# Stacked graph network: graph convolution, gated recurrent updates, fused subgraph convolutions

A Trainium2 kernel in raw Bass, and a series of changes to it. Each change is traced through the code, then its result is given.

The kernel runs three stages over a batch of graphs: `run_a` handles four graphs per step, `run_b` alternates two streams of four graphs through `L` gated layers, and `run_c` handles sixteen graphs per step over five node groups. Each engine walks the same schedule in its own instruction stream, and named semaphores with computed counts order the engines against each other. In `run_b` each stream `s` owns four PSUM banks, `bank[4 * s]` to `bank[4 * s + 3]`, in which PE accumulates high and low parts of split operands. The scalar, vector and pool engines turn those sums into gates, new states and a normalised output, with `tails` naming finished items whose epilogue is still due. In `run_c` the banks hold the support, hidden and output products of the groups, and `YO` is double-buffered against the output DMAs through `c_out`.

## The inputs

The reference program's inputs, by name, type and shape:

~~~text
x: float32 [128, 128, 128]
adj: float32 [128, 128, 128]
nodemask: float32 [128, 128]
L0_gnn_W: float32 [128, 128]
L0_gnn_bias: float32 [128]
L0_gnn_prelu_a: float32 []
L1_gnn_weight: float32 [128, 128]
L1_gnn_bias: float32 [128]
L2_gnn_weight: float32 [5, 128, 128]
L2_gnn_w_ih: float32 [384, 128]
L2_gnn_w_hh: float32 [384, 128]
L2_gnn_b_ih: float32 [384]
L2_gnn_b_hh: float32 [384]
L3_gnn_W1: float32 [5, 128, 256]
L3_gnn_b1: float32 [5, 256]
L3_gnn_W2: float32 [5, 256, 128]
L3_gnn_b2: float32 [5, 128]
L3_gnn_fusion_w: float32 [5]
~~~

## The kernel

This version passes the check below. Parts that the changes do not touch are left out, as marked.

~~~python
from contextlib import ExitStack
import concourse.bass as bass
from concourse import mybir
ALU = mybir.AluOpType
ACT = mybir.ActivationFunctionType
F32 = mybir.dt.float32
F32R = mybir.dt.float32r
F16 = mybir.dt.float16
AX_X = mybir.AxisListType.X
P = 128
EPS = 1e-5
RUNS = [[(0, 25)], [(0, 9)], [(0, 1), (9, 6)], [(6, 3), (12, 3)], [(3, 3), (9, 3)]]
SIZES = [sum(n for _, n in runs) for runs in RUNS]
OFFS = [sum(SIZES[:g]) for g in range(len(SIZES))]
SLOTS = sum(SIZES)
NODES = SIZES[0]
NG = len(RUNS)
SQ = [n * n for n in SIZES]
SQ_OFFS = [sum(SQ[:g]) for g in range(NG)]
def graph_stack_kernel(nc, x, adj, nodemask, w0, bias0, prelu_a, w1, bias1, gw, w_ih, w_hh,
                       b_ih, b_hh, l3_w1, l3_b1, l3_w2, l3_b2, fusion_w, out):
    B, N, D = x.shape
    L = gw.shape[0]
    G4 = 4
    STEPS_A = B // G4
    ITERS = B // (2 * G4)
    GC = 16
    STEPS_C = B // GC
    PAIRS = GC // 2
    QUADS = GC // G4
    QN = G4 * NODES
    ADDED = SLOTS - NODES
    ON_POOL = 8
    ON_ACT = GC - ON_POOL
    GATE = 3 * D
    HC = l3_w1.shape[2] // P
    CS = GC * SLOTS
    SMALL = 6 + NG + NG * HC
    assert N == P and D == P
    an_dram = nc.dram_tensor("an_dram", (B, sum(SQ)), F32, kind="Internal").ap()
    adj_nm = adj.rearrange("s n m -> n s m")
# ... lines 42 to 44 left out
    with ctx:
        def sem(name):
            return ctx.enter_context(nc.semaphore(name))
        def sb(name, shape, dt=F32, scope=ctx):
            return scope.enter_context(nc.sbuf_tensor(name, shape, dt))
# ... lines 50 to 72 left out
        psum = ctx.enter_context(nc.psum_tensor("psum", [P, 8 * 512], F32))
# ... lines 74 to 88 left out
        ADJ = [sb(f"adj{i}", [P, G4 * N], scope=sa) for i in range(4)]
        X0 = [sb(f"x0_{i}", [P, G4 * D], scope=sa) for i in range(4)]
        ADJT = [sb(f"adjT{i}", [P, G4 * N], scope=sa) for i in range(4)]
# ... lines 92 to 94 left out
        UP = sb("up", [P, G4 * D], scope=sa)
        UN = sb("un", [P, G4 * D], scope=sa)
# ... lines 97 to 114 left out
        ADJR = [sb(f"adjr{s}", [P, G4 * N]) for s in range(2)]
        X3Q = [X2S[0], X2S[1], ADJR[0], ADJR[1]]
        assert QUADS * D == G4 * D and N == D
        YB = [sb(f"yb{s}", [P, G4 * D]) for s in range(2)]
        STB = [sb(f"stb{s}", [P, G4 * 6]) for s in range(2)]
        MVB = [sb(f"mvb{s}", [P, G4 * 2]) for s in range(2)]
        VEB = [sb(f"veb{s}", [P, G4]) for s in range(2)]
        RSB = [sb(f"rsb{s}", [P, G4]) for s in range(2)]
        sbb = ExitStack()
        A16 = [sb(f"a16_{s}", [P, G4 * N], F16, scope=sbb) for s in range(2)]
        HT = [sb(f"ht{s}", [P, G4 * N], scope=sbb) for s in range(2)]
        HT_HI = [sb(f"hth{s}", [P, G4 * N], F32R, scope=sbb) for s in range(2)]
        HT_LO = [sb(f"htl{s}", [P, G4 * N], F32R, scope=sbb) for s in range(2)]
        PT_HI = [sb(f"pth{s}", [P, G4 * N], F32R, scope=sbb) for s in range(2)]
        PT_LO = [sb(f"ptl{s}", [P, G4 * N], F32R, scope=sbb) for s in range(2)]
        HN_HI = [sb(f"hnh{s}", [P, G4 * D], F16, scope=sbb) for s in range(2)]
        HN_LO = [sb(f"hnl{s}", [P, G4 * D], F16, scope=sbb) for s in range(2)]
        RT = [sb(f"rt{s}", [P, G4 * N], scope=sbb) for s in range(2)]
        ZW = [sb(f"zw{s}", [P, G4 * N], scope=sbb) for s in range(2)]
        ZH = [sb(f"zh{s}", [P, G4 * N], scope=sbb) for s in range(2)]
        sbb.close()
        SP_T = sb("sp_t", [P, CS])
        HID = [sb(f"hid{c}", [P, CS]) for c in range(HC)]
        TT = sb("tt", [P, CS])
        TN = sb("tn", [P, PAIRS * P])
        OT = sb("ot", [P, GC * NODES])
        OA = sb("oa", [P, GC * ADDED])
        YO = sb("yo", [P, 2 * GC * D])
        STC = sb("stc", [P, GC * 6])
        MVC = sb("mvc", [P, 2 * GC * 2])
        VEC = sb("vec", [P, GC])
        RSC = sb("rsc", [P, 2 * GC])
        NMC = sb("nmc", [P, 2 * GC])
        XQ = [sb(f"xq{i}", [P, QUADS * D]) for i in range(2)]
        STQ = sb("stq", [P, QUADS * 6])
        MVQ = sb("mvq", [P, QUADS * 2])
        VEQ = sb("veq", [P, QUADS])
        RSQ = sb("rsq", [P, QUADS])
# ... lines 153 to 184 left out
        def sem2(name):
            return [sem(f"{name}{s}") for s in range(2)]
# ... lines 187 to 212 left out
        def steps_a(role):
            last_lag = 5
            total = STEPS_A + last_lag
            def peeled(k):
                role(k, k % 4, lambda lag: 0 <= k - lag < STEPS_A)
            return peeled, total
        def run_a(eng, role):
            peeled, total = steps_a(role)
            for k in range(8):
                peeled(k)
            with eng.Fori(2, STEPS_A // 4) as j:
                for m in range(4):
                    role(j * 4 + m, m, lambda lag: True)
            for k in range(STEPS_A, total):
                peeled(k)
        items = [(s, l) for l in range(L) for s in range(2)]
        def run_b(eng, half_step):
            n = len(items)
            def item(i, it):
                at = it + i // n
                if isinstance(at, int) and not 0 <= at < ITERS:
                    return None
                return (*items[i % n], at)
            def half(j, it):
                tails = [t if t and t[1] == L - 1 else None for t in (item(j - d, it) for d in (2, 3, 4, 5))]
                half_step(item(j, it), item(j - 1, it), item(j + 1, it), tails)
            def body(it):
                for j in range(n):
                    half(j, it)
            half(-1, 0)
            body(0)
            with eng.Fori(1, ITERS - 1) as it:
                body(it)
            body(ITERS - 1)
            for j in range(5):
                half(n + j, ITERS - 1)
        def run_c(step):
            for k in range(STEPS_C + 2):
                step(k, lambda lag: 0 <= k - lag < STEPS_C)
        def wait_apart(eng, signal, value):
            eng.wait_ge(w_ident, 2)
            eng.wait_ge(signal, value)
        def slots(t, g):
            return t.rearrange("p (s c) -> p s c", c=SLOTS)[:, :, OFFS[g]:OFFS[g] + SIZES[g]]
        def slots2(lo, g):
            two = psum[:, lo * 512:(lo + 2) * 512].rearrange("p (b x) -> p b x", b=2)[:, :, 0:GC // 2 * SLOTS]
            return two.rearrange("p b (s c) -> p b s c", c=SLOTS)[:, :, :, OFFS[g]:OFFS[g] + SIZES[g]]
        def by_group(lo, g):
            second = 0 < g < NG - 1
            c = GC * (OFFS[g] - NODES) if second else GC * NODES if g else 0
            return bank[lo + second][:, c:c + GC * SIZES[g]]
        def grp(t, g):
            return t[:, GC * OFFS[g]:GC * (OFFS[g] + SIZES[g])]
        def per_graph(ap, g):
            return ap.rearrange("p (s n) -> p s n", n=SIZES[g])
        def cols(t, i):
            return t[:, i * P:(i + 1) * P]
        def v4(t):
            return t.rearrange("p (s d) -> p s d", s=G4)
        @block.sync
        def _(sp):
# ... lines 274 to 290 left out
            def load_a(k, m, has):
                if not has(0):
                    return
                if not (isinstance(k, int) and k < 4):
                    sp.wait_ge(a_xu, k - 3)
                sp.dma_start(v4(ADJ[m][:, :]), adj_nm[:, bass.ds(k * G4, G4), :]).then_inc(a_ld[m], 16)
                sp.dma_start(v4(X0[m][:, :]), x_nm[:, bass.ds(k * G4, G4), :]).then_inc(a_ld[m], 16)
            for k in range(4):
                load_a(k, k, lambda lag: True)
            sp.dma_start(adj25[:, :].rearrange("s (i j) -> s i j", i=NODES),
                         adj[:, 0:NODES, 0:NODES]).then_inc(w_ld_a25, 16)
            sp.dma_start(fw[:, :], fusion_w.partition_broadcast(P)).then_inc(w_ld_fw, 16)
            sp.dma_start(v1[:, :].rearrange("p (g e) -> p g e", g=NG),
# ... lines 304 to 309 left out
            def load_b(s, it):
                if not (isinstance(it, int) and it == 0):
                    sp.wait_ge(b_t0[s], it)
                    sp.wait_ge(b_hnl[s], L * it - (L - 1))
                    sp.wait_ge(b_a16[s], it)
                q = it * 2 + s
                sp.dma_start(X2S[s][:, :], x2[:, bass.ds(q * G4 * D, G4 * D)]).then_inc(b_ldx[s], 16)
                sp.dma_start(v4(ADJR[s][:, :]), adj_nm[:, bass.ds(q * G4, G4), :]).then_inc(b_lda[s], 16)
            sp.wait_ge(w_v, W_AN)
            sp.dma_start(an_dram, anT[:, :]).then_inc(an_st, 16)
# ... lines 320 to 343 left out
            def load_c(k):
                for s in range(2):
                    sp.wait_ge(b_x3[s], (k + 1) * G4 * GC // (2 * G4))
                xv = x2[0:NODES, k * GC * D:(k + 1) * GC * D].rearrange("p (q t d) -> p q t d", t=G4, d=D)
                for t in range(G4):
                    sp.dma_start(X3Q[k % 4][t * NODES:(t + 1) * NODES, :].rearrange("p (q d) -> p q d", d=D),
                                 xv[:, :, t, :]).then_inc(c_ldx[k % 4], 16)
# ... lines 351 to 357 left out
            for k in range(STEPS_C + 2):
# ... lines 359 to 367 left out
                if 1 <= k <= STEPS_C:
# ... lines 369 to 371 left out
                    sp.dma_start(out_nm[NODES:N, (k - 1) * GC:k * GC, :],
                                 YO[NODES:N, h * GC * D:(h + 1) * GC * D].rearrange("p (s d) -> p s d", s=GC))\
                      .then_inc(c_out[h], 16)
            for i in range(2):
                sp.wait_ge(c_out[i], 16 * (STEPS_C // 2))
                sp.wait_ge(c_outq[i], 16 * G4 * (STEPS_C // 2))
        @block.gpsimd
        def _(pool):
            nc.gpsimd.memset(ident[:, :], 0.0).then_inc(w_ident, 1)
            pool.wait_ge(w_ident, 1)
            nc.gpsimd.affine_select(out=ident[:, :], in_=ident[:, :], compare_op=ALU.not_equal, fill=1.0,
                                    base=0, pattern=[[-1, P]], channel_multiplier=1).then_inc(w_ident, 1)
            nc.gpsimd.memset(half[:, :], -0.5).then_inc(w_consts, 1)
            nc.gpsimd.memset(half53[:, :], -0.5).then_inc(w_consts, 1)
            nc.gpsimd.memset(eps[:, :], EPS).then_inc(w_consts, 1)
            nc.gpsimd.memset(minus[:, :], -1.0).then_inc(w_consts, 1)
            nc.gpsimd.memset(ones_k[:, :].bitcast(F32), 1.0).then_inc(w_zero, 1)
            for i in range(2):
                nc.gpsimd.memset(bias_kn[i][:, :].bitcast(F32), 0.0).then_inc(w_zero, 1)
            pool.wait_ge(w_consts, 4)
            pool.wait_ge(w_v, W_DEG)
            nc.gpsimd.tensor_tensor(dinv[:, :], deg[:, :], half53[:, :], ALU.pow).then_inc(w_pow, 1)
            def rstd(mv, ve, rs, n, s_mv, at, s_ve, s_rs):
                pool.wait_ge(s_mv, at)
                nc.gpsimd.tensor_tensor(ve[:, :], mv.rearrange("p (s t) -> p s t", t=2)[:, :, 1],
                                        eps[:, 0:n], ALU.add).then_inc(s_ve, 1)
                pool.wait_ge(s_ve, at)
                nc.gpsimd.tensor_tensor(rs, ve[:, :], half[:, 0:n], ALU.pow).then_inc(s_rs, 1)
            def step_a(k, m, has):
                p = m % 2
                if has(1):
                    pool.wait_ge(a_up, k)
                    if has(3):
                        pool.wait_ge(a_x1, k - 2)
                    nc.gpsimd.tensor_tensor(WS0[(m - 1) % 2][:, :], UP[:, :], X0[(m - 1) % 4][:, :], ALU.add)\
                      .then_inc(a_xu, 1)
                if has(2):
                    rstd(MV0[p][:, :], VE0, RS0[p][:, :], G4, a_mv0, k - 1, a_ve0, a_rs0)
                if has(4):
                    rstd(MV1[p][:, :], VE1, RS1[p][:, :], G4, a_mv1, k - 3, a_ve1, a_rs1)
                    nc.gpsimd.tensor_tensor(NM1[p][:, :], MV1[p][:, 0:2 * G4:2], minus[:, 0:G4], ALU.mult)\
                      .then_inc(a_nmn, 1)
                    pool.wait_ge(a_rs1, k - 3)
                    pool.wait_ge(a_nmn, k - 3)
                    nc.gpsimd.tensor_tensor(NM1[p][:, :], NM1[p][:, :], RS1[p][:, :], ALU.mult)\
                      .then_inc(a_nm1, 1)
            run_a(pool, step_a)
            pool.wait_ge(a_x2, STEPS_A)
            for h in range(2):
                w = B // 2 * SLOTS
                nc.gpsimd.memset(n2[:, h * w:(h + 1) * w], 0.0).then_inc(n2_zero, 1)
                nc.gpsimd.memset(m2[:, h * w:(h + 1) * w], 0.0).then_inc(n2_zero, 1)
            def half_b(cur, prev, nxt, tails):
                if cur:
                    s, l, it = cur
                    n1 = it * L + l + 1
                    pool.wait_ge(b_hth[s], n1)
                    if l == 0:
                        pool.wait_ge(b_h0[s], it + 1)
                    nc.gpsimd.tensor_tensor(HT_LO[s][:, :], HT[s][:, :], HT_HI[s][:, :].bitcast(F32),
                                            ALU.subtract).then_inc(b_htl[s], 1)
                if prev:
                    s, l, it = prev
                    n1 = it * L + l + 1
                    pool.wait_ge(b_z[s], n1)
                    nc.gpsimd.tensor_tensor(ZH[s][:, :], ZW[s][:, :], HT[s][:, :], ALU.mult)\
                      .then_inc(b_zh[s], 1)
                if tails[0]:
                    s, l, it = tails[0]
                    q = it * 2 + s
                    wait_apart(pool, b_ye[s], it + 1)
                    nc.gpsimd.tensor_tensor(v4(YB[s][:, :]), v4(YB[s][:, :]),
                                            maskT[:, bass.ds(q * G4, G4)].unsqueeze(2).to_broadcast([P, G4, D]),
                                            ALU.mult).then_inc(b_ym[s], 1)
                    wait_apart(pool, b_ym[s], it + 1)
                    nc.gpsimd.tensor_tensor(YB[s][:, :], YB[s][:, :], x2[:, bass.ds(q * G4 * D, G4 * D)],
                                            ALU.add).then_inc(b_y[s], 1)
                if tails[2]:
                    s, l, it = tails[2]
                    rstd(MVB[s][:, :], VEB[s], RSB[s][:, :], G4, b_mv[s], it + 1, b_ve[s], b_rs[s])
            run_b(pool, half_b)
            def step_c(k, has):
                if has(1):
                    wait_apart(pool, c_rs, k)
                    if k >= 3:
                        pool.wait_ge(c_out[(k + 1) % 2], 16 * ((k - 1) // 2))
                    c0, c1 = (k + 1) % 2 * GC + ON_ACT, (k + 1) % 2 * GC + GC
                    yo = YO[:, c0 * D:c1 * D].rearrange("p (s d) -> p s d", d=D)
                    x3 = x2[:, ((k - 1) * GC + ON_ACT) * D:k * GC * D].rearrange("p (s d) -> p s d", d=D)
                    nc.gpsimd.tensor_tensor(yo, x3, MVC[:, 2 * c0:2 * c1:2].unsqueeze(2).to_broadcast([P, ON_POOL, D]),
                                            ALU.subtract).then_inc(c_dev, 1)
                    pool.wait_ge(c_dev, k)
                    nc.gpsimd.tensor_tensor(yo, yo, RSC[:, c0:c1].unsqueeze(2).to_broadcast([P, ON_POOL, D]),
                                            ALU.mult).then_inc(c_yop, 1)
                if has(2):
                    pool.wait_ge(c_mvq, k - 1)
                    nc.gpsimd.tensor_tensor(VEQ[0:QN, :], MVQ[0:QN, 1:2 * QUADS:2], eps[0:QN, 0:QUADS], ALU.add)\
                      .then_inc(c_veq, 1)
                    pool.wait_ge(c_veq, k - 1)
                    nc.gpsimd.tensor_tensor(RSQ[0:QN, :], VEQ[0:QN, :], half[0:QN, 0:QUADS], ALU.pow)\
                      .then_inc(c_rsq, 1)
                if has(0):
                    if k >= 2:
                        pool.wait_ge(c_yoh, 2 * (k - 1))
                        pool.wait_ge(c_yop, k - 1)
                    h = k % 2
                    rstd(MVC[:, h * GC * 2:(h + 1) * GC * 2], VEC, RSC[:, h * GC:(h + 1) * GC], GC,
                         c_mv, k + 1, c_ve, c_rs)
            run_c(step_c)
        @block.scalar
        def _(act):
            act.wait_ge(w_tr, 1)
            nc.scalar.activation(maskT[:, :], bank[5][:, 0:P], ACT.Copy).then_inc(w_ev, 1)
            nc.scalar.activation(wT[:, 0:3 * P], bank[6][:, 0:3 * P], ACT.Copy).then_inc(w_ev, 1)
            nc.scalar.activation(wT[:, 3 * P:7 * P], bank[4][:, :], ACT.Copy).then_inc(w_ev, 1)
            nc.scalar.activation(wT[:, 7 * P:8 * P], bank[5][:, P:2 * P], ACT.Copy).then_inc(w_ev, 1)
            nc.scalar.activation(smallT[:, :], bank[5][:, 2 * P:2 * P + SMALL], ACT.Copy).then_inc(w_ev, 1)
            nc.scalar.activation(wh_hi[:, :], bank[7][:, 0:3 * P], ACT.Copy).then_inc(w_hi, 1)
            for l in range(L):
                act.wait_ge(w_prod, l + 1)
# ... lines 492 to 496 left out
            def step_a(k, m, has):
# ... lines 498 to 502 left out
                if has(0):
                    act.wait_ge(a_tadj, k + 1)
                    if has(4):
                        act.wait_ge(a_y1, k - 3)
                    nc.scalar.activation(ADJT[m][:, :], bank[0][:, :], ACT.Copy).then_inc(a_adjT, 1)
                if has(3):
                    act.wait_ge(a_y1, k - 2)
                    nc.scalar.activation(YT1[:, :], bank[3][:, :], ACT.Copy).then_inc(a_yT1, 1)
                if has(1):
                    if has(2):
                        act.wait_ge(a_w0, k - 1)
                    nc.scalar.activation(UN[:, :], bank[2][:, :], ACT.Relu, scale=-1.0).then_inc(a_un, 1)
                if has(0):
                    act.wait_ge(a_y0, k + 1)
                    nc.scalar.activation(YT0[:, :], bank[1][:, :], ACT.Copy).then_inc(a_yT0, 1)
                if has(5):
                    wait_apart(act, a_nm1, k - 4)
                    p = (m - 5) % 2
                    for i in range(G4):
                        last = nc.scalar.activation(x2[:, bass.ds(((k - 5) * G4 + i) * D, D)],
                                                    cols(WS1[p], i), ACT.Identity,
                                                    bias=NM1[p][:, i:i + 1], scale=RS1[p][:, i:i + 1])
                    last.then_inc(a_x2, 1)
            run_a(act, step_a)
            def half_b(cur, prev, nxt, tails):
                if tails[0]:
                    s, l, it = tails[0]
                    act.wait_ge(b_tp[s], it * L + L)
                    nc.scalar.activation(YB[s][:, :], bank[4 * s][:, :], ACT.Copy).then_inc(b_ye[s], 1)
                if prev:
                    s, l, it = prev
                    act.wait_ge(b_Z[s], it * L + l + 1)
                    nc.scalar.activation(ZW[s][:, :], bank[4 * s + 1][:, :], ACT.Sigmoid,
                                         bias=brz[:, 1:2]).then_inc(b_z[s], 1)
                if cur:
                    s, l, it = cur
                    act.wait_ge(b_at[s], it * L + l + 1)
                    nc.scalar.activation(PT_HI[s][:, :], bank[4 * s + 3][:, :], ACT.Copy)\
                      .then_inc(b_ph[s], 1)
                if prev:
                    s, l, it = prev
                    act.wait_ge(b_t2[s], it * L + l + 1)
                    nc.scalar.activation(bank[4 * s + 2][:, :], RT[s][:, :], ACT.Tanh, bias=nbn[:, 0:1], scale=-1.0)\
                      .then_inc(b_n[s], 1)
                if cur:
                    s, l, it = cur
                    act.wait_ge(b_R[s], it * L + l + 1)
                    nc.scalar.activation(RT[s][:, :], bank[4 * s][:, :], ACT.Sigmoid,
                                         bias=brz[:, 0:1]).then_inc(b_r[s], 1)
                if nxt:
                    s, l, it = nxt
                    if l == 0:
                        act.wait_ge(b_ldx[s], 16 * it + 16)
                        if not (isinstance(it, int) and it == 0):
                            act.wait_ge(b_at[s], it * L)
                        nc.scalar.activation(HN_HI[s][:, :], X2S[s][:, :], ACT.Copy).then_inc(b_hnh[s], 1)
                        act.wait_ge(b_t0[s], it + 1)
                        nc.scalar.activation(HT_HI[s][:, :], bank[4 * s + 2][:, :], ACT.Copy)\
                          .then_inc(b_hth[s], 1)
                        if not (isinstance(it, int) and it == 0):
                            act.wait_ge(b_tp[s], it * L)
                        nc.scalar.activation(HT[s][:, :], bank[4 * s + 2][:, :], ACT.Copy).then_inc(b_h0[s], 1)
                    else:
                        act.wait_ge(b_h[s], it * L + l)
                        nc.scalar.activation(HT_HI[s][:, :], HT[s][:, :], ACT.Copy).then_inc(b_hth[s], 1)
                        act.wait_ge(b_tp[s], it * L + l)
                        nc.scalar.activation(HN_HI[s][:, :], bank[4 * s][:, :], ACT.Copy)\
                          .then_inc(b_hnh[s], 1)
            act.wait_ge(w_v, W_BRZ)
            act.wait_ge(a_x2, STEPS_A)
            run_b(act, half_b)
            def apply_c(k, some):
                h = k % 2
                for i in some:
                    c = h * GC + i
                    last = nc.scalar.activation(YO[:, c * D:(c + 1) * D],
                                                x2[:, (k * GC + i) * D:(k * GC + i + 1) * D],
                                                ACT.Identity, bias=NMC[:, c:c + 1], scale=RSC[:, c:c + 1])
                last.then_inc(c_yoh, 1)
            def step_c(k, has):
                if has(1):
                    wait_apart(act, c_nm, k)
                    if k >= 3:
                        act.wait_ge(c_out[(k + 1) % 2], 16 * ((k - 1) // 2))
                    apply_c(k - 1, range(ON_ACT // 2))
                if has(0):
                    act.wait_ge(c_s, k + 1)
                    nc.scalar.activation(SP_T[:, :].rearrange("p (b x) -> p b x", b=2),
                                         psum[:, 2 * 512:4 * 512].rearrange("p (b x) -> p b x", b=2)[:, :, 0:CS // 2],
                                         ACT.Copy).then_inc(c_st, 1)
                if has(1):
                    act.wait_ge(c_n, k)
                    nc.scalar.activation(TN[0:2 * SLOTS, :], psum[0:2 * SLOTS, 6 * 512:8 * 512], ACT.Copy)\
                      .then_inc(c_tn, 1)
                if has(0):
                    act.wait_ge(c_h[0], k + 1)
                    for g in range(NG):
                        last = nc.scalar.activation(grp(HID[0], g), by_group(0, g), ACT.Relu,
                                                    bias=b1T[:, g * HC:g * HC + 1])
                    last.then_inc(c_rh[0], 1)
                if has(1):
                    act.wait_ge(c_o, k)
                    ov = OT[:, :].rearrange("p (b s c) -> p b s c", b=2, c=NODES)
                    oa = OA[:, :].rearrange("p (b s c) -> p b s c", b=2, c=ADDED)
                    for g in range(NG):
                        c = OFFS[g] - NODES
                        nc.scalar.activation(oa[:, :, :, c:c + SIZES[g]] if g else ov, slots2(2, g), ACT.Relu,
                                             bias=nwb2[:, g:g + 1], scale=nw[:, g:g + 1]).then_inc(c_ro, 1)
                    apply_c(k - 1, range(ON_ACT // 2, ON_ACT))
                if has(0):
                    act.wait_ge(c_t, k + 1)
                    for g in TT_ON_ACT:
                        last = nc.scalar.activation(slots(TT[:, :], g), per_graph(by_group(4, g), g), ACT.Copy)
                    last.then_inc(c_tt, 1)
            for s in range(2):
                act.wait_ge(b_tp[s], ITERS * L)
            run_c(step_c)
        @block.vector
        def _(dve):
            def norm(tile, st, mv, n, s_in, at, s_bs, s_mv):
                wait_apart(dve, s_in, at)
                for i in range(n):
                    last = nc.vector.bn_stats(st[:, 6 * i:6 * i + 6], tile[:, i * D:(i + 1) * D])
                last.then_inc(s_bs, 1)
                wait_apart(dve, s_bs, at)
                for i in range(n):
                    last = nc.vector.bn_aggr(mv[:, 2 * i:2 * i + 2], st[:, 6 * i:6 * i + 6])
                last.then_inc(s_mv, 1)
            def apply(dst, tile, mv, rs, n, s_rs, at, s_out):
                dve.wait_ge(s_rs, at)
                for i in range(n):
                    last = nc.vector.tensor_scalar(dst(i), tile[:, i * D:(i + 1) * D], mv[:, 2 * i:2 * i + 1],
                                                   rs[:, i:i + 1], ALU.subtract, ALU.mult)
                last.then_inc(s_out, 1)
# ... lines 637 to 645 left out
            dve.wait_ge(w_zero, 3)
            nc.vector.tensor_scalar(nalpha[:, :], alpha[:, :], -1.0, None, ALU.mult).then_inc(w_bias, 1)
            for i in range(2):
                nc.vector.tensor_copy(bias_hi[i][32:33, :], bias_in[i][32:33, :]).then_inc(w_bias_hi, 1)
# ... lines 650 to 658 left out
            def link(ins):
                count[0] += 1
                ins.then_inc(w_v, 1)
                dve.wait_ge(w_v, count[0])
# ... lines 663 to 709 left out
            def step_a(k, m, has):
                if has(1):
                    dve.wait_ge(a_un, k)
                    dve.wait_ge(a_xu, k)
                    nc.vector.scalar_tensor_tensor(WS0[(m - 1) % 2][:, :], UN[:, :], nalpha[:, 0:1],
                                                   WS0[(m - 1) % 2][:, :], ALU.mult, ALU.add).then_inc(a_w0, 1)
                if has(2):
                    p = m % 2
# ... lines 718 to 731 left out
            run_a(dve, step_a)
            def half_b(cur, prev, nxt, tails):
                if nxt and nxt[1] == 0:
                    s, l, it = nxt
                    dve.wait_ge(b_lda[s], 16 * it + 16)
                    if not (isinstance(it, int) and it == 0):
                        dve.wait_ge(b_at[s], it * L)
                    nc.vector.tensor_scalar(A16[s][:, :], ADJR[s][:, :], 0.0, None, ALU.not_equal)\
                      .then_inc(b_a16[s], 1)
# ... lines 741 to 797 left out
            def step_c(k, has):
# ... lines 799 to 848 left out
                if has(1):
# ... lines 850 to 852 left out
                    for done, (n0, cnt, at) in enumerate(ADDS):
                        if done == ADDS_FREE:
                            dve.wait_ge(c_add, (k - 1) * len(ADDS) + done)
                        nc.vector.tensor_tensor(ov[:, :, n0:n0 + cnt], ov[:, :, n0:n0 + cnt],
                                                oa[:, :, at:at + cnt], ALU.add).then_inc(c_add, 1)
                if has(0):
                    dve.wait_ge(c_t, k + 1)
# ... lines 860 to 864 left out
        def _(pe):
# ... lines 866 to 883 left out
            pe.wait_ge(w_bias, 5)
            def four(dst, lhs, rhs, signal, bias=None):
                if bias is not None:
                    mm(dst[:, :], ones_k[:, :], bias[:, :], start=True, stop=False)
                for i in range(G4):
                    last = mm(cols(dst, i), lhs(i), rhs(i), start=bias is None, stop=bias is None or i == G4 - 1)
                last.then_inc(signal, 1)
# ... lines 891 to 917 left out
            def support(k):
                pe.wait_ge(c_ldx[k % 4], 16 * G4 * (k // 4 + 1))
                w4 = G4 * SLOTS
                for q in range(QUADS):
                    c = q % 2 * w4
                    last = mm(bank[2 + q // 2][:, c:c + w4], X3Q[k % 4][0:QN, q * D:(q + 1) * D],
                              m2[0:QN, (k * QUADS + q) * w4:(k * QUADS + q + 1) * w4], start=True, stop=True)
                last.then_inc(c_s, 1)
            def hi_passes(dst, w_h, w_l, col, h, start):
                mm(dst[:, :], w_h[:, col:col + P], h[:, :], start=start, stop=False)
                mm(dst[:, :], w_l[:, col:col + P], h[:, :], start=False, stop=False)
            def lo_pass(dst, w_h, col, lo, stop):
                return mm(dst[:, :], w_h[:, col:col + P], lo[:, :], start=False, stop=stop)
            def start(s, it):
                pe.wait_ge(b_ldx[s], 16 * it + 16)
                if not (isinstance(it, int) and it == 0):
                    pe.wait_ge(b_h[s], it * L)
                for i in range(G4):
                    last = nc.tensor.transpose(cols(bank[4 * s + 2], i), cols(X2S[s], i), ident[:, :])
                last.then_inc(b_t0[s], 1)
            def half_b(cur, prev, nxt, tails):
                if cur:
                    s, l, it = cur
                    n0 = it * L + l
                    n1 = n0 + 1
                    first = isinstance(n0, int) and n0 == 0
                    g = l * GATE
                    b_r0, b_z1, b_n2, b_m3 = bank[4 * s:4 * s + 4]
                    pe.wait_ge(b_hth[s], n1)
                    if not first:
                        pe.wait_ge(b_z[s], n0)
                    hi_passes(b_z1, wh_hi, wh_lo, P, HT_HI[s], True)
                    if l == 0:
                        pe.wait_ge(b_a16[s], it + 1)
                    if not first:
                        pe.wait_ge(b_t2[s], n0)
                    pe.wait_ge(b_hnh[s], n1)
                    for i in range(G4):
                        mm(cols(b_m3, i), cols(HN_HI[s], i), cols(A16[s], i), start=i == 0, stop=False,
                           skip_group_check=True)
                    pe.wait_ge(b_hnl[s], n1)
                    for i in range(G4):
                        last = mm(cols(b_m3, i), cols(HN_LO[s], i), cols(A16[s], i), start=False, stop=i == G4 - 1,
                                  skip_group_check=True)
                    last.then_inc(b_at[s], 1)
                    if l == 0:
                        pe.wait_ge(b_h0[s], it + 1)
                    hi_passes(b_n2, wh_hi, wh_lo, 2 * P, HT_HI[s], True)
                    if l == 0 and not first:
                        pe.wait_ge(b_ye[s], it)
                    hi_passes(b_r0, wh_hi, wh_lo, 0, HT_HI[s], True)
                    pe.wait_ge(b_ph[s], n1)
                    hi_passes(b_r0, wx_hi, wx_lo, g, PT_HI[s], False)
                    pe.wait_ge(b_htl[s], n1)
                    lo_pass(b_r0, wh_hi, 0, HT_LO[s], False)
                    pe.wait_ge(b_pl[s], n1)
                    lo_pass(b_r0, wx_hi, g, PT_LO[s], True).then_inc(b_R[s], 1)
                    lo_pass(b_z1, wh_hi, P, HT_LO[s], False)
                    hi_passes(b_m3, wx_hi, wx_lo, g + 2 * P, PT_HI[s], True)
                    lo_pass(b_n2, wh_hi, 2 * P, HT_LO[s], True).then_inc(b_hn[s], 1)
                if nxt and nxt[1] == 0:
                    start(nxt[0], nxt[2])
                if prev:
                    s, l, it = prev
                    if not cur:
                        pe.wait_ge(l3_ld, 16 * L3_LOADS)
                        pe.wait_ge(b_h[0], ITERS * L)
                        pe.wait_ge(b_t2[0], ITERS * L)
                        support(0)
                    pe.wait_ge(b_h[s], it * L + l + 1)
                    for i in range(G4):
                        last = nc.tensor.transpose(cols(bank[4 * s], i), cols(HT[s], i), ident[:, :])
                    last.then_inc(b_tp[s], 1)
                if cur:
                    s, l, it = cur
                    hi_passes(b_z1, wx_hi, wx_lo, g + P, PT_HI[s], False)
                    lo_pass(b_m3, wx_hi, g + 2 * P, PT_LO[s], True).then_inc(b_I[s], 1)
                    lo_pass(b_z1, wx_hi, g + P, PT_LO[s], True).then_inc(b_Z[s], 1)
            pe.wait_ge(a_x2, STEPS_A)
            run_b(pe, half_b)
            def step_c(k, has):
                if has(2):
                    pe.wait_ge(c_add, (k - 1) * len(ADDS))
                    for q in range(QUADS):
                        last = nc.tensor.transpose(bank[0][0:QN, q * P:(q + 1) * P], OT[:, q * QN:(q + 1) * QN],
                                                   ident[:, :])
                    last.then_inc(c_f, 1)
                if has(0) and has(1):
                    if k >= 2:
                        pe.wait_ge(c_ro, NG * (k - 1))
                    support(k)
                if has(1):
                    pe.wait_ge(c_tt, k)
                    pe.wait_ge(c_tts, k)
                    for i in range(PAIRS):
                        last = nc.tensor.transpose(psum[0:W2, 6 * 512 + i * P:6 * 512 + (i + 1) * P],
                                                   TT[:, i * W2:(i + 1) * W2], ident[:, :])
                    last.then_inc(c_n, 1)
                def hid(c, lo):
                    for g in range(NG):
                        last = mm(by_group(lo, g), v1[:, (g * HC + c) * P:(g * HC + c + 1) * P],
                                  slots(SP_T[:, :], g), start=True, stop=True)
                    last.then_inc(c_h[c], 1)
                if has(0):
                    pe.wait_ge(c_st, k + 1)
                    if k == 0:
                        pe.wait_ge(b_ye[0], ITERS)
                        pe.wait_ge(b_z[0], ITERS * L)
                    if has(2):
                        pe.wait_ge(c_xq, k - 1)
                    hid(0, 0)
                if has(1):
                    pe.wait_ge(c_tn, k)
                    for i in range(PAIRS):
                        c = i % (PAIRS // 2) * W2
                        last = mm(bank[2 + i // (PAIRS // 2)][:, c:c + W2], TN[0:W2, i * P:(i + 1) * P],
                                  n2[0:W2, ((k - 1) * PAIRS + i) * W2:((k - 1) * PAIRS + i + 1) * W2],
                                  start=True, stop=True)
                    last.then_inc(c_o, 1)
                if has(0):
                    if k == 0:
                        pe.wait_ge(b_h[1], ITERS * L)
                        pe.wait_ge(b_t2[1], ITERS * L)
                    hid(1, 6)
                    if k == 0:
                        pe.wait_ge(b_ye[1], ITERS)
                        pe.wait_ge(b_z[1], ITERS * L)
                    for c in range(HC):
                        pe.wait_ge(c_rh[c], k + 1)
                        for g in range(NG):
                            last = mm(by_group(4, g), v2[:, (g * HC + c) * P:(g * HC + c + 1) * P],
                                      grp(HID[c], g), start=c == 0 and g < 2, stop=c == HC - 1 and g >= NG - 2,
                                      skip_group_check=True)
                    last.then_inc(c_t, 1)
            run_c(step_c)
W_BRZ, W_FMX, W_DEG, W_AN, W_ALL = 2, 4, 9, 13, 16
ADDS = [(0, 9, 0), (9, 6, 10), (0, 1, 9), (6, 3, 16), (12, 3, 19), (3, 3, 22), (9, 3, 25)]
ADDS_FREE = 2
TT_ON_ACT, TT_ON_DVE = (0, 4), (1, 2, 3)
L3_LOADS = 4 * sum(len(r) for r in RUNS) + 2 * NG
_INS = ['x', 'adj', 'nodemask', 'L0_gnn_W', 'L0_gnn_bias', 'L0_gnn_prelu_a', 'L1_gnn_weight', 'L1_gnn_bias',
        'L2_gnn_weight', 'L2_gnn_w_ih', 'L2_gnn_w_hh', 'L2_gnn_b_ih', 'L2_gnn_b_hh', 'L3_gnn_W1', 'L3_gnn_b1',
        'L3_gnn_W2', 'L3_gnn_b2', 'L3_gnn_fusion_w']
def kernel(**inputs):
    import numpy as _np
    import concourse.bacc as _bacc
    from concourse import mybir as _mybir
    from concourse.bass_utils import run_bass_kernel_spmd as _run
    nc = _bacc.Bacc("TRN2", target_bir_lowering=False, num_devices=1)
    arrays, args = {}, []
    for name in _INS:
# ... lines 1069 to 1072 left out
        args.append(nc.dram_tensor(f"in_{name}_dram", a.shape, _mybir.dt.from_np(a.dtype), kind="ExternalInput").ap())
    shape = tuple(inputs['x'].shape)
    args.append(nc.dram_tensor("out_0_dram", shape, _mybir.dt.float32, kind="ExternalOutput").ap())
# ... lines 1076 to 1079 left out
~~~

## The check

Each version is built for the chip and then run in the instruction-level simulator with its race detector on. The run must end, and the outputs must be finite and agree with the reference within bounds. A version can fail by a data race (a PSUM bank conflict among them), a semaphore race, a deadlock, NaN or inf, wrong values, a read of memory that it has not written, or a refusal by the build. The simulator fills memory that was never written with NaN and refuses most reads of bytes that still belong to an earlier tile.

## Change 1, to the kernel above

~~~diff
--- before.py
+++ after.py
@@ -1046,7 +1046,7 @@
                         pe.wait_ge(c_rh[c], k + 1)
                         for g in range(NG):
                             last = mm(by_group(4, g), v2[:, (g * HC + c) * P:(g * HC + c + 1) * P],
-                                      grp(HID[c], g), start=c == 0 and g < 2, stop=c == HC - 1 and g >= NG - 2,
+                                      grp(HID[c], g), start=c == 0 and g < 2, stop=c == HC - 1 and g in (0, NG - 1),
                                       skip_group_check=True)
                     last.then_inc(c_t, 1)
             run_c(step_c)
~~~

The change gives the stop flag of the last `v2` pass in the `c_t` stage to groups 0 and `NG - 1`, where groups `NG - 2` and `NG - 1` had it. Two things are to be checked: whether group `NG - 1` still accumulates correctly in `bank[4]` after group 0's stop there, and whether groups 1 to 3 in `bank[5]` can be read after `c_t` with the flags they carry.

`by_group(4, g)` puts group 0 at columns 0 to 399 of `bank[4]` and group `NG - 1` at 400 to 495. `start=c == 0 and g < 2` gives each bank one start per step: group 0's in `bank[4]`, group 1's in `bank[5]`. The Trainium skill (PSUM — Partial Sum Buffer) states that the start flag clears written-bits, over the whole bank in the quadrants written, and that the stop flag has no observable effect. At `c == 0` group 4 therefore finds clear bits, overwrites and sets them. At later `c` it finds them set and adds, whether or not group 0 carried a stop.

Groups 1 to 3 fill columns 0 to 351 of `bank[5]`, and none now carries a stop. Their readers come after `c_t`, as `dve.wait_ge(c_t, k + 1)` shows. `last.then_inc(c_t, 1)` hangs on the final matmul, group 4 of the last `c`. Matmuls complete in program order, so every pass has landed. Hardware allows a synchronised read of an open accumulation group, these matmuls carry `skip_group_check=True`, and the next step's group 1 start clears the bits again.

Verdict: it passes the check.

Result: the version passed the check.

## Change 2, to the kernel above

~~~diff
--- before.py
+++ after.py
@@ -559,15 +559,21 @@
                         act.wait_ge(b_t0[s], it + 1)
                         nc.scalar.activation(HT_HI[s][:, :], bank[4 * s + 2][:, :], ACT.Copy)\
                           .then_inc(b_hth[s], 1)
-                        if not (isinstance(it, int) and it == 0):
-                            act.wait_ge(b_tp[s], it * L)
-                        nc.scalar.activation(HT[s][:, :], bank[4 * s + 2][:, :], ACT.Copy).then_inc(b_h0[s], 1)
                     else:
                         act.wait_ge(b_h[s], it * L + l)
                         nc.scalar.activation(HT_HI[s][:, :], HT[s][:, :], ACT.Copy).then_inc(b_hth[s], 1)
                         act.wait_ge(b_tp[s], it * L + l)
                         nc.scalar.activation(HN_HI[s][:, :], bank[4 * s][:, :], ACT.Copy)\
                           .then_inc(b_hnh[s], 1)
+                if tails[1]:
+                    s, l, it = tails[1]
+                    act.wait_ge(b_tp[s], it * L + L)
+                    nc.scalar.activation(YB[s][:, :], bank[4 * s][:, :], ACT.Copy).then_inc(b_ye[s], 1)
+                if nxt and nxt[1] == 0:
+                    s, l, it = nxt
+                    if not (isinstance(it, int) and it == 0):
+                        act.wait_ge(b_tp[s], it * L)
+                    nc.scalar.activation(HT[s][:, :], bank[4 * s + 2][:, :], ACT.Copy).then_inc(b_h0[s], 1)
             act.wait_ge(w_v, W_BRZ)
             act.wait_ge(a_x2, STEPS_A)
             run_b(act, half_b)
@@ -583,7 +589,7 @@
                 if has(1):
                     wait_apart(act, c_nm, k)
                     if k >= 3:
-                        act.wait_ge(c_out[(k + 1) % 2], 16 * ((k - 1) // 2))
+                        act.wait_ge(c_out[(k + 1) % 2], 32 * ((k - 1) // 2))
                     apply_c(k - 1, range(ON_ACT // 2))
                 if has(0):
                     act.wait_ge(c_s, k + 1)
~~~

The change gives the scalar engine a second copy into `YB`, under `tails[1]`, issues the `HT` copy after it, and multiplies by 32 in that engine's `c_out` wait. Two things are to be checked: whether `act` can reach the `b_ye[s]` signal before any wait of its own that depends on it, and whether `c_out` can reach the new value before step `k` writes `YO`.

The first hunk adds a `YB[s]` copy under `tails[1]`; the copy under `tails[0]` lies in no hunk and remains. It still signals `b_ye[s]` at the top of its half, so `pe.wait_ge(b_ye[s], it)` does not hold `act`. Stream 0's last layer reaches `tails[1]` at half 1 of the next trip, where `nxt` is layer 1 of stream 0. There `act` copies `bank[0]` into `HN_HI[0]`, signals `b_hnh[0]`, and then reads `bank[0]` again for `YB[0]`.

What `b_hnh[0]` releases runs beside that extra read. In `half_b` PE awaits `b_ye[s]` only at `l == 0`. For layer 1, the signals of `act` that it awaits before `hi_passes(b_r0, ...)` writes `bank[0]` are `b_hth`, `b_z` and `b_hnh`, all made before the extra read. Two engines on one bank and quadrant collide, reads included.

`c_out[h]` gains 16 per stored chunk. At `k == 3` the value 32 needs the store of the very chunk this step writes. That second fault lies in `run_c`, which `act` enters after `run_b`.

Verdict: it fails with a data race.

Result: the version failed with a data race.

~~~text
PsumBankConflict: PSUM bank conflict (core 0): DVE READ(psum) and the earlier Activation READ(psum) both use PSUM bank 0, partitions 0-31, and nothing orders them: the earlier instruction is Activation instruction #379 and engine DVE is only synchronized with Activation instructions through #378. Two engines may not access one 2048-byte PSUM bank within the same 32-partition quadrant at the same time, reads included and whether or not their bytes overlap (here partitions 0-127 on Activation and 0-127 on DVE): the bank is one single-ported RAM per partition and the hardware does not arbitrate. On trn2 the NEFF runs to completion and NRT reports TRAINIUM_NC_ERROR_TYPE_PSUM_COLLISION (NRT_EXEC_COMPLETED_WITH_ERR, code 1004), a colliding read can return corrupted data and a colliding Activation or DVE write is mostly dropped; measured for every pairing of a PE write, an Activation read or write and a DVE read or write in one block, clean across quadrants and across banks. Order the two with a semaphore wait, or put them on different banks. (neuron-cc's scheduler fences such pairs, in a pass concourse does not run; Tile serializes the accesses to each PSUM bank.)
[cut]
~~~

## Change 3, on top of change 1

~~~diff
--- before.py
+++ after.py
@@ -258,9 +258,8 @@
             two = psum[:, lo * 512:(lo + 2) * 512].rearrange("p (b x) -> p b x", b=2)[:, :, 0:GC // 2 * SLOTS]
             return two.rearrange("p b (s c) -> p b s c", c=SLOTS)[:, :, :, OFFS[g]:OFFS[g] + SIZES[g]]
         def by_group(lo, g):
-            second = 0 < g < NG - 1
-            c = GC * (OFFS[g] - NODES) if second else GC * NODES if g else 0
-            return bank[lo + second][:, c:c + GC * SIZES[g]]
+            c = GC * (OFFS[g] - NODES) if g else 0
+            return bank[lo + (g > 0)][:, c:c + GC * SIZES[g]]
         def grp(t, g):
             return t[:, GC * OFFS[g]:GC * (OFFS[g] + SIZES[g])]
         def per_graph(ap, g):
@@ -1053,7 +1052,7 @@
 W_BRZ, W_FMX, W_DEG, W_AN, W_ALL = 2, 4, 9, 13, 16
 ADDS = [(0, 9, 0), (9, 6, 10), (0, 1, 9), (6, 3, 16), (12, 3, 19), (3, 3, 22), (9, 3, 25)]
 ADDS_FREE = 2
-TT_ON_ACT, TT_ON_DVE = (0, 4), (1, 2, 3)
+TT_ON_ACT, TT_ON_DVE = (0, 3, 4), (1, 2)
 L3_LOADS = 4 * sum(len(r) for r in RUNS) + 2 * NG
 _INS = ['x', 'adj', 'nodemask', 'L0_gnn_W', 'L0_gnn_bias', 'L0_gnn_prelu_a', 'L1_gnn_weight', 'L1_gnn_bias',
         'L2_gnn_weight', 'L2_gnn_w_ih', 'L2_gnn_w_hh', 'L2_gnn_b_ih', 'L2_gnn_b_hh', 'L3_gnn_W1', 'L3_gnn_b1',
~~~

The change places group `NG - 1` in the second bank of `by_group`, after group 3, and moves group 3's copy into `TT` from the vector to the scalar engine. Two things are to be checked: whether group `NG - 1`'s columns fit that bank, overlap no other group and are covered by group 1's start, and whether `act` and `dve`, both released by `c_t`, access `bank[5]` safely.

The new `by_group` starts groups 1 to 4 at columns 0, 144, 256 and 352 of the second bank, with widths 144, 112, 96 and 96. The last ends at 448 of 512, and no two overlap. Group 1 is issued before groups 2 to 4, and its start at `c == 0` clears the written-bits of the whole bank, so group 4's first pass overwrites and its later passes add.

In the version it starts from, `act` took groups 0 and 4, both in `bank[4]`, and the vector engine took groups 1 to 3, all in `bank[5]`. Now `TT_ON_ACT` holds 0, 3 and 4, and groups 3 and 4 share `bank[5]` with groups 1 and 2 of `TT_ON_DVE`.

`act.wait_ge(c_t, k + 1)` and `dve.wait_ge(c_t, k + 1)` release both engines on one signal, and `act` has no further wait before its copies. The Trainium skill's PSUM page states that two engines may not be in one bank and quadrant together, reads and disjoint columns included. Group 3's read by `act` is unordered against the vector engine's reads in `bank[5]`.

Verdict: it fails with a data race.

Result: the version failed with a data race.

~~~text
PsumBankConflict: PSUM bank conflict (core 0): Activation READ(psum) and the earlier DVE READ(psum) both use PSUM bank 5, partitions 0-31, and nothing orders them: the earlier instruction is DVE instruction #2173 and engine Activation is only synchronized with DVE instructions through #2171. Two engines may not access one 2048-byte PSUM bank within the same 32-partition quadrant at the same time, reads included and whether or not their bytes overlap (here partitions 0-127 on DVE and 0-127 on Activation): the bank is one single-ported RAM per partition and the hardware does not arbitrate. On trn2 the NEFF runs to completion and NRT reports TRAINIUM_NC_ERROR_TYPE_PSUM_COLLISION (NRT_EXEC_COMPLETED_WITH_ERR, code 1004), a colliding read can return corrupted data and a colliding Activation or DVE write is mostly dropped; measured for every pairing of a PE write, an Activation read or write and a DVE read or write in one block, clean across quadrants and across banks. Order the two with a semaphore wait, or put them on different banks. (neuron-cc's scheduler fences such pairs, in a pass concourse does not run; Tile serializes the accesses to each PSUM bank.)
[cut]
~~~

## Change 4, to the kernel above

~~~diff
--- before.py
+++ after.py
@@ -966,15 +966,15 @@
                     if l == 0 and not first:
                         pe.wait_ge(b_ye[s], it)
                     hi_passes(b_r0, wh_hi, wh_lo, 0, HT_HI[s], True)
+                    pe.wait_ge(b_htl[s], n1)
+                    lo_pass(b_n2, wh_hi, 2 * P, HT_LO[s], True).then_inc(b_hn[s], 1)
+                    lo_pass(b_r0, wh_hi, 0, HT_LO[s], False)
                     pe.wait_ge(b_ph[s], n1)
                     hi_passes(b_r0, wx_hi, wx_lo, g, PT_HI[s], False)
-                    pe.wait_ge(b_htl[s], n1)
-                    lo_pass(b_r0, wh_hi, 0, HT_LO[s], False)
+                    lo_pass(b_z1, wh_hi, P, HT_LO[s], False)
                     pe.wait_ge(b_pl[s], n1)
                     lo_pass(b_r0, wx_hi, g, PT_LO[s], True).then_inc(b_R[s], 1)
-                    lo_pass(b_z1, wh_hi, P, HT_LO[s], False)
                     hi_passes(b_m3, wx_hi, wx_lo, g + 2 * P, PT_HI[s], True)
-                    lo_pass(b_n2, wh_hi, 2 * P, HT_LO[s], True).then_inc(b_hn[s], 1)
                 if nxt and nxt[1] == 0:
                     start(nxt[0], nxt[2])
                 if prev:
@@ -990,8 +990,8 @@
                     last.then_inc(b_tp[s], 1)
                 if cur:
                     s, l, it = cur
+                    lo_pass(b_m3, wx_hi, g + 2 * P, PT_LO[s], True).then_inc(b_I[s], 1)
                     hi_passes(b_z1, wx_hi, wx_lo, g + P, PT_HI[s], False)
-                    lo_pass(b_m3, wx_hi, g + 2 * P, PT_LO[s], True).then_inc(b_I[s], 1)
                     lo_pass(b_z1, wx_hi, g + P, PT_LO[s], True).then_inc(b_Z[s], 1)
             pe.wait_ge(a_x2, STEPS_A)
             run_b(pe, half_b)
@@ -1054,6 +1054,7 @@
 ADDS = [(0, 9, 0), (9, 6, 10), (0, 1, 9), (6, 3, 16), (12, 3, 19), (3, 3, 22), (9, 3, 25)]
 ADDS_FREE = 2
 TT_ON_ACT, TT_ON_DVE = (0, 4), (1, 2, 3)
+ZERO_PARTS = 8
 L3_LOADS = 4 * sum(len(r) for r in RUNS) + 2 * NG
 _INS = ['x', 'adj', 'nodemask', 'L0_gnn_W', 'L0_gnn_bias', 'L0_gnn_prelu_a', 'L1_gnn_weight', 'L1_gnn_bias',
         'L2_gnn_weight', 'L2_gnn_w_ih', 'L2_gnn_w_hh', 'L2_gnn_b_ih', 'L2_gnn_b_hh', 'L3_gnn_W1', 'L3_gnn_b1',
~~~

The change reorders the tensor engine's passes in `half_b`, putting the `HT_LO` passes before later `PT_HI` and `PT_LO` passes and signalling `b_hn` and `b_I` earlier, and adds a constant. Two things are to be checked: whether `b_htl[s]` can be reached without anything behind its earlier wait, and whether `b_hn` and `b_I` still follow every pass their readers need.

Between `hi_passes(b_r0, wh_hi, wh_lo, 0, HT_HI[s], True)` and the old `b_htl[s]` wait stood the `b_ph[s]` wait and two matmuls without a `then_inc`. Moving the wait above them puts behind it no PE signal that used to precede it. `b_htl[s]` comes from the pool's `HT_LO` subtraction, which awaits `b_hth[s]` and, at layer 0, `b_h0[s]`; PE awaits both earlier in the half. The wait is met.

`b_hn` now hangs on the third and last pass into `b_n2`, and `b_I` on the last of the three `wx` passes into `b_m3`, whose `hi_passes` still follow the `b_pl[s]` wait. The Trainium skill (TensorE page) states that matmuls complete in program order, so each signal covers its bank, and the passes left for `cur` go to other banks.

`b_R` and `b_Z` each still follow all six passes of their bank. The last reader of `HT_LO[s]` is now the `b_z1` pass. Before rewriting `HT_LO[s]` the pool awaits `b_z[s]`, which `act` gives after `b_Z[s]`. `PT_HI[s]` is now read after `b_I[s]`, but `act` awaits `b_Z[s]` before it rewrites `PT_HI[s]`.

Verdict: it passes the check.

Result: the version passed the check.
